# A change to a kernel

A Trainium2 kernel in raw Bass. Each change is traced through the code before it is run; then its result is given, and at the end why.

## The inputs

From the reference program:

~~~python
kernel_name = 'mk_macaron_d2_jaxref_r8_de8af8'
~~~

The reference program's inputs, by name, type and shape:

~~~text
L0_attn_xq: float32 [8, 512, 128]
L0_attn_time_mix_k: float32 [1, 1, 128]
L0_attn_time_mix_v: float32 [1, 1, 128]
L0_attn_time_mix_r: float32 [1, 1, 128]
L0_attn_time_mix_g: float32 [1, 1, 128]
L0_attn_time_decay: float32 [16]
L0_attn_time_faaaa: float32 [16]
L0_attn_W_r: float32 [128, 128]
L0_attn_W_k: float32 [128, 128]
L0_attn_W_v: float32 [128, 128]
L0_attn_W_g: float32 [128, 128]
L0_attn_W_o: float32 [128, 128]
L0_attn_ln_w: float32 [128]
L0_attn_ln_b: float32 [128]
L0_ffn_w_router: float32 [128, 8]
L0_ffn_w_gating: float32 [128, 8]
L0_ffn_w_gate: float32 [8, 128, 512]
L0_ffn_w_up: float32 [8, 128, 512]
L0_ffn_w_down: float32 [8, 512, 128]
L1_attn_w_qkv: float32 [3, 16, 8, 128]
L1_attn_w_o: float32 [128, 128]
L1_ffn_router_w: float32 [8, 128]
L1_ffn_router_b: float32 [8]
L1_ffn_expert_w: float32 [8, 128, 128]
L1_ffn_expert_b: float32 [8, 128]
~~~

## The kernel

This version passes the check below. Parts that the changes do not touch are left out, as marked.

~~~python
from contextlib import ExitStack
import concourse.bass as bass
import numpy as np
from concourse import mybir
F32 = mybir.dt.float32
F16 = mybir.dt.float16
I32 = mybir.dt.int32
BF16 = mybir.dt.bfloat16
ALU = mybir.AluOpType
ACT = mybir.ActivationFunctionType
AX_X = mybir.AxisListType.X
ds = bass.ds
P = 128
BANK = 512
# ... lines 15 to 24 left out
E_GROUP = 32
# ... lines 26 to 29 left out
NB, S, C = 8, 512, 128
SUB = S // P
# ... lines 32 to 34 left out
NG, HG = 4, 4
GC = HG * K
HR = P // HG
# ... lines 38 to 49 left out
    at, out = 0, {}
# ... lines 51 to 59 left out
HALF, HALF_N = columns([("ident", P), ("ones", P), ("k_hi", NG * P), ("k_lo", NG * P),
# ... lines 61 to 63 left out
def build(nc, x, ffn_router, ffn_w, lin, col, bias, con, half, big, out):
    with ExitStack() as ctx:
        def sb(name, cols, dt=F32):
            return ctx.enter_context(nc.sbuf_tensor(name, [P, cols], dt))
        def sem(name):
            return ctx.enter_context(nc.semaphore(name))
        psum = ctx.enter_context(nc.psum_tensor("psum", [P, 8 * BANK], F32))
        def bank(i, a=0, b=BANK):
            return psum[:, i * BANK + a:i * BANK + b]
# ... lines 73 to 77 left out
        causal_sb = sb("causal_sb", HG * P + HR, BF16)
# ... lines 79 to 169 left out
        e_bias = raw[:, S // 2:S // 2 + BANK // 2].bitcast(F16)
# ... lines 171 to 177 left out
        q_stack = [[t[:, g * S:(g + 1) * S] for g in range(NG)] for t in (carve(NG * S, F16), ffn_u[0][:, 0:NG * S])]
        k_stack = [[t[:, g * S:(g + 1) * S] for g in range(NG)] for t in (carve(NG * S, F16), ffn_u[0][:, NG * S:2 * NG * S])]
        neg_max = [carve(HG * SUB) for _ in range(2)]
        block_max = [carve(HG * SUB * SUB) for _ in range(2)]
# ... lines 182 to 213 left out
        def own_columns(n):
            return by(v_by_head[n], HG)[:, :, 0:C].rearrange("p r (g c) -> p r g c", g=NG)[:, :, :, 0:K]
        def stack_tile(t, odd, g, rows=slice(0, P), a=0, n=S):
            at = (odd * NG + g) * S + a
            return t[rows, at:at + n]
# ... lines 219 to 231 left out
        def xseq(t, b, before=0):
# ... lines 233 to 235 left out
        def by(t, n):
            return t.rearrange("p (n c) -> p n c", n=n)
# ... lines 238 to 267 left out
        def mark_others(engine):
            rank = e_rank.rearrange("p (q o e) -> p q o e", q=SUB, o=1).to_broadcast([P, SUB, P // E_GROUP, E])
            first = e_first.rearrange("p (q o c) -> p q o c", q=SUB, o=1).to_broadcast([P, SUB, P // E_GROUP, E])
            return engine.tensor_tensor(e_not.rearrange("p (q o c) -> p q o c", q=SUB, c=E_GROUP)[:, :, :, 0:E], first, rank, ALU.subtract)
# ... lines 272 to 287 left out
        for i, kind in enumerate(PHASES):
# ... lines 289 to 339 left out
        s_mqst = [sem(f"mq_stack_loaded{g}") for g in range(NG)]
        s_mkst = [sem(f"mk_stack_loaded{g}") for g in range(NG)]
        s_mmax = [sem(f"max_row_loaded{g}") for g in range(NG)]
        s_mTp, s_mTc, s_yraw, s_ytp, s_drec, s_ytok = [
            sem(n) for n in ("max_transposed", "max_copied", "weighted_values_copied", "weighted_values_transposed",
                             "denominator_rec", "attention_normed")]
        s_p1, s_p1used = sem("scores_by_query_in_psum"), sem("scores_by_query_used")
        s_p2, s_p2exp = sem("scores_by_key_in_psum"), sem("probs_ready")
        s_mjoin = sem("attention_maxima_joined")
        s_pmask, s_pvq = sem("probs_masked"), sem("probs_used")
        block = ctx.enter_context(nc.Block())
        PIECES = [[(0, 0)], [(1, 0)], [(2, 0), (3, 2 * P)]]
# ... lines 352 to 361 stand in the diff
        SCORED, USED = KT * NG, 2 * SUB
        @block.sync
        def _(sp):
# ... lines 365 to 371 left out
            sp.dma_start(half_sb[:, 0:half_first], half[:, 0:half_first]).then_inc(s_con1, 16)
# ... lines 373 to 383 left out
            sp.dma_start(half_sb[:, half_first:], half[:, half_first:HALF_LOADED]).then_inc(s_con, 16)
            before = BIG["queries_before"][0]
            for r in range(HG):
                rows = slice(r * HR, (r + 1) * HR)
                sp.dma_start(by(causal_sb[rows, 0:HG * P], HG), big[:, before:before + P].rearrange("(i k) q -> k i q", k=HR)).then_inc(s_causal, 16)
                sp.dma_start(causal_sb[rows, HG * P:HG * P + HR], big[0:HR, 0:HR]).then_inc(s_causal, 16)
# ... lines 390 to 395 left out
            def x_high(n, b):
                sp.wait_ge(s_xhi, n + SUB)
                sp.dma_start(by(xseq(x_hi, b), SUB), x_halves[:, 0:S], transpose=True).then_inc(s_xturn, 16)
            def x_low(n, b):
                sp.wait_ge(s_xlo, n + SUB)
                sp.dma_start(by(xseq(x_lo, b), SUB), x_halves[:, S:2 * S], transpose=True).then_inc(s_xturn, 16)
# ... lines 402 to 432 left out
            sp.dma_start(e_rows[0:E, :], half[0:E, EXPERT_ROWS:HALF_N]).then_inc(s_erows_in, 16)
# ... lines 434 to 438 left out
            for i in range(4):
                c = slice(i % 2 * BANK, (i % 2 + 1) * BANK)
# ... lines 441 to 447 left out
            def attention():
                sp.wait_ge(s_mset, 2)
                def q_load(b, g):
# ... lines 451 to 453 left out
                    sp.dma_start(q_stack[b % 2][g], stack_rows(q_parts, g)).then_inc(s_mqst[g], 16)
                def k_load(b, g):
# ... lines 456 to 458 left out
                    sp.dma_start(k_stack[b % 2][g], stack_rows(k_parts, g)).then_inc(s_mkst[g], 16)
                def max_rows(u):
                    b, g = u // NG, u % NG
                    sp.wait_ge(s_mTc, u + 1)
                    sp.dma_start(q_stack[b % 2][g][MAX_ROW:P:HR, :], max_row[0:HG * SUB, :]).then_inc(s_mmax[g], 16)
# ... lines 464 to 497 left out
        def _(pool):
# ... lines 499 to 506 left out
            pool.memset(by(x_hi[:], NB)[:, :, 0:XPAD], 0.0).then_inc(s_pool_const, 1)
            pool.memset(by(x_lo[:], NB)[:, :, 0:XPAD], 0.0).then_inc(s_pool_const, 1)
# ... lines 509 to 562 left out
            def moe(ph):
# ... lines 564 to 586 left out
                if use == 0:
# ... lines 588 to 593 left out
                    for v in v_aug:
                        pool.memset(by(v, SUB * H)[:, :, K:2 * K], 1.0).then_inc(s_mset, 1)
                    for t in block_max:
# ... lines 597 to 662 left out
            def attention(ph, start, rest):
                n0 = ph["n0"]
                zero = pool.to_reg(0.0)
                def mask(u, g, j):
# ... lines 667 to 669 left out
                    diagonals = by(probs[g % 2][i], HG)[:, :, at:at + P]
# ... lines 671 to 701 left out
            for ph in plan:
                if ph["kind"] == "F":
                    ffn(ph, (1, 2) if ph["i"] == 0 else (), True)
                elif ph["kind"] == "M":
# ... lines 706 to 709 left out
        def _(act):
# ... lines 711 to 718 left out
            def ffn(ph, start, rest):
# ... lines 720 to 740 left out
                def rwkv_distances(heads):
                    for h in heads:
# ... lines 743 to 833 left out
            def moe(ph, start, rest):
# ... lines 835 to 895 left out
                with act.Fori(1, NB // 2 - 1) as pair:
                    for odd in range(2):
                        body(2 * pair + odd, odd, True, True)
                body(NB - 2, 0, ph["next"], True)
                body(NB - 1, 1, ph["next"], False)
            def rwkv(ph, early=None, late=None):
# ... lines 902 to 912 left out
                def r_high(b, at=PROJ):
                    high(b, at, s_rp, s_rstk, by(r_parts, PARTS)[:, 0:2], s_rhi)
                def k_high(b, at=PROJ):
                    high(b, at, s_kp, s_krstk, by(kr_parts, PARTS)[:, 0:3:2], s_khi)
# ... lines 917 to 939 left out
                def widen_rstd(b):
                    act.wait_ge(s_grstd, b + 1)
                    g_wide, g_rstd = gn_set(b)[2], gn_set(b)[5]
                    act.activation(by(g_wide, SUB * H), over(g_rstd, SUB * H, K), ACT.Copy).then_inc(s_gwide, 1)
# ... lines 944 to 1001 left out
            def attention(ph, start, rest):
# ... lines 1003 to 1008 left out
                def q_high(b, at=7):
# ... lines 1010 to 1012 left out
                    act.activation(by(q_parts, 4)[:, 0:2], twice(at), ACT.Copy, scale=W_DOWN).then_inc(s_mqhi, 1)
                def k_high(b, at=7):
# ... lines 1015 to 1017 left out
                    act.activation(by(k_parts, 4)[:, 0:3:2], twice(at), ACT.Copy, scale=W_DOWN).then_inc(s_mkhi, 1)
                def exps(u, g, t, at):
                    i, r, pieces = TILES[t]
                    w = TILE_W[i]
                    act.wait_ge(s_p2, SCORED + KT * u + t + 1)
                    act.wait_ge(s_pvq, SUB * u + pieces[-1][0] + 1)
# ... lines 1024 to 1033 left out
                def v_copy(b, odd, at):
                    act.wait_ge(s_mvp, b + 1)
                    act.wait_ge(s_pvq, SUB * NG * (b - 1) + USED if not (isinstance(b, int) and b < 2) else USED)
                    act.activation(by(v_aug[odd], SUB * H)[:, :, 0:K], by(bank(at), SUB * H), ACT.Copy, scale=W_DOWN).then_inc(s_mv_in, 1)
# ... lines 1038 to 1143 left out
            for ph in plan:
                if ph["kind"] == "F":
                    ffn(ph, (1, 2) if ph["i"] == 0 else (), True)
                elif ph["kind"] == "M":
                    attention(ph, 0, True)
                elif ph["kind"] == "E":
# ... lines 1150 to 1153 left out
        def _(dve):
# ... lines 1155 to 1184 left out
            def ffn(ph, start, rest):
# ... lines 1186 to 1195 left out
                def shift_logits(r):
                    step(r, 1)
                    dve.tensor_reduce(lg_max, by(lg, 2 * SUB), AX_X, ALU.max).then_inc(s_rstep, 1)
                    step(r, 2)
                    dve.tensor_tensor(by(lg_shift, 2 * SUB), by(lg, 2 * SUB), over(lg_max, 2 * SUB, E), ALU.subtract).then_inc(s_lgs, 1)
                def exp_sums(r):
                    ex = lg_exp.rearrange("p (g s e) -> p g s e", g=SUB, s=2)
                    dve.wait_ge(s_exp, SUB * (r + 1))
                    dve.tensor_reduce(sm_sum, by(lg_exp, 2 * SUB), AX_X, ALU.add).then_inc(s_rstep, 1)
                    dve.tensor_tensor(by(cw_num, SUB), ex[:, :, 0], ex[:, :, 1], ALU.mult).then_inc(s_rstep, 1)
                def cw_sums(r):
# ... lines 1207 to 1209 left out
                    dve.tensor_reduce(cw_sum, by(cw_num, SUB), AX_X, ALU.add).then_inc(s_rstep, 1)
# ... lines 1211 to 1215 left out
                def cw_weights(r):
                    step(r, 8)
                    dve.scalar_tensor_tensor(by(cw_new, SUB), by(cw_num, SUB), 0.5 * W_DOWN, over(cw_rec, SUB, E), ALU.mult,
# ... lines 1219 to 1223 left out
                def hidden(c, q, k, first, opening=False):
                    dve.wait_ge(s_u, c + 1)
                    dve.wait_ge(s_s, c + 1)
                    if not (first and k < HSLOTS):
# ... lines 1228 to 1251 left out
                def rwkv_decay(j):
# ... lines 1253 to 1256 left out
                    part = by(w_intra[:, j * S:(j + 1) * S], HG)
# ... lines 1258 to 1260 left out
                def rwkv_weights(j, k):
                    if k == 0 and j == 0:
                        values = raw_("mixed")[:, 2 * C:3 * C]
                        dve.tensor_reduce(g_var[:, 0:H], by(values, H), AX_X, ALU.add).then_inc(s_vcen, 1)
                        dve.wait_ge(s_vcen, 1)
                        dve.scalar_tensor_tensor(by(values, H), over(g_var[:, 0:H], H, K), -1.0 / K, by(values, H), ALU.mult, ALU.add).then_inc(s_vcen, 1)
# ... lines 1267 to 1339 left out
                def body(b, last):
                    c, q = c0 + b * CHUNKS, q0 + b * E
                    static = isinstance(b, int)
                    first = static and b == 0
# ... lines 1344 to 1346 left out
                    for k in range(CHUNKS):
                        if not (last and k + 3 >= CHUNKS):
                            hidden(c + k + 3, q, k + 3, first and not f, opens_late(f, b) and k + 3 < CHUNKS)
                        if not (last and k + 2 >= CHUNKS):
                            h_low(c + k + 2, k + 2, opens_late(f, b) and k + 2 < CHUNKS)
                        if k == 1 and not first:
# ... lines 1353 to 1412 left out
            def moe(ph, start, rest):
# ... lines 1414 to 1417 left out
                def route(b):
                    dve.wait_ge(s_elg, b + 1)
                    dve.tensor_reduce(e_max, by(bank(7, 0, SUB * E), SUB), AX_X, ALU.max).then_inc(s_estep, 1)
                    step(b, 1)
                    dve.tensor_tensor(by(e_shift, SUB), by(bank(7, 0, SUB * E), SUB), over(e_max, SUB, E), ALU.subtract).then_inc(s_esh, 1)
                def first_of(b):
                    dve.wait_ge(s_erank, b + 1)
                    dve.wait_ge(s_enot, b)
                    dve.tensor_reduce(e_first, by(e_rank, SUB), AX_X, ALU.max).then_inc(s_efirst, 1)
# ... lines 1427 to 1433 left out
                def invert_sum(b):
                    dve.wait_ge(s_eexp, b + 1)
                    dve.tensor_reduce(e_sum, by(e_exp, SUB), AX_X, ALU.add).then_inc(s_estep, 1)
# ... lines 1437 to 1439 left out
                def pick_expert(t, k):
# ... lines 1441 to 1443 left out
                    experts = psum[:, at * BANK:(at + 2) * BANK]
                    dve.tensor_reduce(e_pick[:, k * P:(k + 1) * P], experts.rearrange("p (e c) -> p c e", e=E), AX_X, ALU.max).then_inc(s_epick, 1)
# ... lines 1446 to 1502 left out
            def rwkv(ph, early=None, late=None):
                n0 = ph["n0"]
                def r_weighed(b, at=PROJ):
                    dve.wait_ge(s_rhi, b + 1)
                    dve.wait_ge(s_av, SUB * b)
                    dve.tensor_tensor(by(seq(r_decay, b % 2), SUB), by(bank(at), SUB),
                                      w_query.rearrange("p (o i) -> p o i", o=1).to_broadcast([P, SUB, P]), ALU.mult).then_inc(s_rdec, 1)
                def weigh_keys(u, n, at=KV):
# ... lines 1511 to 1514 left out
                    dve.tensor_tensor(by(k_w[n], H), by(bank(at, 0, C), H), over(w_key, H, K), ALU.mult).then_inc(s_kw, 1)
# ... lines 1516 to 1525 left out
                def weigh(u, n):
                    dve.wait_ge(s_attp, u + 1)
                    dve.wait_ge(s_av, u + 3)
                    dve.tensor_tensor(att[n % 2], psum[:, ATT * BANK:(ATT + HG) * BANK], w_intra, ALU.mult).then_inc(s_attw, 1)
# ... lines 1530 to 1615 left out
            def attention(ph, start, rest):
                n0 = ph["n0"]
                def q_low(b, at=7):
                    dve.wait_ge(s_mqhi, b + 1)
                    dve.scalar_tensor_tensor(q_parts[:, 2 * S:3 * S], bank(at), W_DOWN, q_parts[:, 0:S], ALU.mult, ALU.subtract).then_inc(s_mqlo, 1)
                def k_low(b, at=7):
                    dve.wait_ge(s_mkhi, b + 1)
# ... lines 1623 to 1641 stand in the diff
                        dve.wait_ge(s_p1used, QT * (u + 1) + 2)
                        if u > 1:
                            dve.wait_ge(s_mTp, u - 1)
                        dve.tensor_reduce(neg_max[g % 2].rearrange("p (r c a) -> p r a c", r=HG, c=2), block_max[g % 2].rearrange("p (r a c s) -> p r a c s", r=HG, a=2, c=2),
                                          AX_X, ALU.min).then_inc(s_mjoin, 1)
# ... lines 1647 to 1649 left out
                def normalise(u, b, g, odd):
                    dve.wait_ge(s_ytp, u + 1)
                    cols = bank(6).rearrange("p (q r c) -> p q r c", q=SUB, r=HG)
                    dve.reciprocal(by(den_rec, SUB * HG), by(bank(6), SUB * HG)[:, :, K:K + 1]).then_inc(s_drec, 1)
# ... lines 1654 to 1671 left out
                for u in range(2):
                    for n in range(QT):
                        maxima(u, u, n)
                begin(dve, ph["i"])
                def body(b):
                    odd, u, before, more = b % 2, NG * b, b > 0, b < NB - 1
                    nx, bx = n0 + SUB * b + LEAD, (b + 2) % NB
                    maxima(u + 2, 2, 0)
                    maxima(u + 2, 2, 1)
                    maxima(u + 2, 2, 2)
                    maxima(u + 2, 2, 3)
                    maxima(u + 2, 2, 4)
# ... lines 1684 to 1690 stand in the diff
                    maxima(u + 3, 3, 1)
# ... lines 1692 to 1698 stand in the diff
                    normalise(u, b, 0, odd)
                    spread(nx)
                    if before:
                        out_low(b - 1, 4)
# ... lines 1703 to 1705 left out
                    if more:
                        maxima(u + 4, 0, 1)
                        maxima(u + 4, 0, 2)
                        maxima(u + 4, 0, 3)
                        maxima(u + 4, 0, 4)
                    if before:
                        add(b - 1, 7)
# ... lines 1713 to 1719 stand in the diff
                        maxima(u + 5, 1, 1)
# ... lines 1721 to 1727 stand in the diff
                for b in range(NB):
                    body(b)
                moe(nxt, (0, 1), False)
                moe(nxt, (2, "spread"), False)
# ... lines 1732 to 1743 left out
            for ph in plan:
                if ph["kind"] == "F":
                    ffn(ph, (1, 3, 2) if ph["i"] == 0 else (), True)
                elif ph["kind"] == "M":
                    attention(ph, 0, True)
                elif ph["kind"] == "E":
# ... lines 1750 to 1753 left out
        def _(pe):
# ... lines 1755 to 1760 left out
            def keep_warm(n, at):
                for _ in range(4 * n):
                    pe.matmul(bank(at, 0, P), ident16, ident16, start=True, stop=True)
            def three(dst, lhs, rhs, first=True, last=True):
                pe.matmul(dst, lhs[0], rhs[0], start=first, stop=False)
                pe.matmul(dst, lhs[0], rhs[1], start=False, stop=False)
                return pe.matmul(dst, lhs[1], rhs[0], start=False, stop=last)
            def ffn(ph, start, rest):
# ... lines 1769 to 1782 left out
                def gate(c, k, b, first):
                    if not first:
                        pe.wait_ge(s_s, c - 1)
                    three(bank(k % 2), part(ffn_g, k), [xseq(t, b) for t in (x_hi, x_lo)]).then_inc(s_g, 1)
                def up(c, k, b, first):
                    if not first:
                        pe.wait_ge(s_h, c - 1)
                    three(bank(5 + k % 2), part(ffn_u, k), [xseq(t, b) for t in (x_hi, x_lo)]).then_inc(s_u, 1)
                def down(c, q, k, opening):
# ... lines 1792 to 1797 left out
                    for n in range(SUB):
                        dst = bank(2 + e % 2, n * P, (n + 1) * P)
                        cols = slice(n * P, (n + 1) * P)
                        pe.matmul(dst, h_hi[r][:, cols], hi, start=k % FC == 0 and n == 0, stop=False, skip_group_check=True)
                        pe.matmul(dst, h_hi[r][:, cols], lo, start=False, stop=False, skip_group_check=True)
                        ins = pe.matmul(dst, h_lo[r][:, cols], hi, start=False, stop=k % FC == FC - 1 and n == SUB - 1, skip_group_check=True)
                    ins.then_inc(s_hfree, 1)
                if 1 in start:
                    if f == 0:
                        pe.wait_ge(s_con1, 48)
                        keep_warm(8, 7)
                        prep_transpose(n0, 4)
                        keep_warm(6, 7)
# ... lines 1811 to 1867 left out
            def moe(ph, start, rest):
# ... lines 1869 to 1875 left out
                def logits(b, s, n):
# ... lines 1877 to 1879 left out
                    pe.matmul(by(bank(7, 0, SUB * E), SUB), ones, router_bias, start=True, stop=True)
                    for q in range(SUB):
                        dst, (hi, lo), (w_hi, w_lo) = bank(7, q * E, (q + 1) * E), parts(s + q), ecols(E * C, E * C + E)
                        pe.matmul(dst, hi, w_hi, start=False, stop=False, skip_group_check=True)
                        pe.matmul(dst, hi, w_lo, start=False, stop=False, skip_group_check=True)
                        ins = pe.matmul(dst, lo, w_hi, start=False, stop=True, skip_group_check=True)
                    ins.then_inc(s_elg, 1)
                def products(t, s, halves=range(2)):
# ... lines 1888 to 1891 left out
                    for half_of in halves:
                        a = half_of * BANK
                        three(bank(2 * expert_banks(t) + half_of), parts(s), ecols(a, a + BANK))
                def bias_and_others(b, tiles, odd):
# ... lines 1896 to 1899 left out
                    for i, k in enumerate(tiles):
                        for half_of in range(2):
                            rows = slice((2 * i + half_of) * E_GROUP, (2 * i + half_of + 1) * E_GROUP)
                            ins = pe.matmul(bank(2 * expert_banks(b * SUB + k) + half_of), e_out[odd][rows, k * P:(k + 1) * P], e_bias[rows, :],
                                            start=False, stop=True, skip_group_check=True)
# ... lines 1905 to 1918 left out
                if use and start:
# ... lines 1920 to 1924 left out
                    if what in range(2 * SUB):
                        k = what // 2
                        if k < 2:
                            pe.wait_ge(s_p1used, QT * UNITS + 1 + k)
# ... lines 1929 to 1941 left out
                def body(b, odd, first, more):
                    nx, sx = n0 + SUB * b + LEAD, SUB * b + LEAD
                    for k in range(SUB):
                        if not (first and k < 2):
# ... lines 1946 to 1952 left out
                            if k == 0 and not more and ph["next"] == ("M",):
                                pe.wait_ge(s_esh, b + 1)
                                keep_warm(3, 7)
# ... lines 1956 to 1958 left out
                            elif k % 2:
                                bias_and_others(b0 + b, (k - 1, k), odd)
                        if k == (1 if first or use and b == 1 else 2) and more:
# ... lines 1962 to 1973 left out
            def rwkv(ph, early=None, late=None):
# ... lines 1975 to 1986 left out
                def r_rest(b, at=PROJ):
                    pe.wait_ge(s_rhi, b + 1)
                    pe.wait_ge(s_rdec, b + 1)
                    pe.matmul(bank(at), minus, r_parts[:, 0:S], start=False, stop=True, skip_group_check=True).then_inc(s_rrest, 1)
# ... lines 1991 to 1993 left out
                def k_rest(b, at=PROJ):
                    pe.wait_ge(s_khi, b + 1)
                    pe.matmul(bank(at), minus, kr_parts[:, 0:S], start=False, stop=True, skip_group_check=True).then_inc(s_krest, 1)
                def weighed_keys(b, n):
                    return (SUB - 1) * b + min(n, SUB - 1)
                def keys_values(u, b, n, at=KV):
# ... lines 2000 to 2003 left out
                    first = C if n == SUB - 1 else 0
                    w = [[t[:, C + first:3 * C] for t in mix_w[m]] for m in range(2)]
                    chunk = [[xchunk(t, b, n, m) for t in (x_hi, x_lo)] for m in range(2)]
                    three(bank(at, first, 2 * C), chunk[0], w[0], True, False)
                    three(bank(at, first, 2 * C), chunk[1], w[1], False, True).then_inc(s_kv, 1)
                def state_product(u, b, n, at=KV):
                    pe.wait_ge(s_vbyh, u + 1)
                    pe.wait_ge(s_kw, weighed_keys(b, n) + 1)
                    for g in range(NG):
                        rows = slice(g * GC, (g + 1) * GC)
                        ins = pe.matmul(bank(at, 2 * C, 3 * C)[rows], k_w[n][:, rows], own_columns(n).rearrange("p r g c -> p g r c"), start=True, stop=True)
                    ins.then_inc(s_stp, 1)
                def scores(u, b, n, odd):
# ... lines 2017 to 2021 left out
                    for g in range(NG):
                        for r in range(HG):
                            rows = slice(r * HR, (r + 1) * HR)
                            ins = pe.matmul(bank(ATT + r, g * P, (g + 1) * P), stack_tile(kr_stack, odd, g, rows, n * P, P),
                                            stack_tile(r_stack, odd, g, rows, n * P, P), start=True, stop=True)
                    ins.then_inc(s_attp, 1)
                def outputs(u, b, n):
# ... lines 2029 to 2031 left out
                    else:
                        pe.wait_ge(s_state, (SUB - 1) * b + n)
                        pe.wait_ge(s_rdec, b + 1)
                        for g in range(NG):
                            rows = slice(g * GC, (g + 1) * GC)
                            pe.matmul(bank(Y, n * P, (n + 1) * P)[rows], state[n][:, rows], r_decay[:, ds((b % 2) * S + n * P, P)], start=True, stop=False)
# ... lines 2038 to 2107 left out
                keep_warm(4, KV)
# ... lines 2109 to 2152 left out
                with pe.Fori(1, NB // 2 - 1) as pair:
                    for odd in range(2):
                        body(2 * pair + odd, odd, 2, True, True)
# ... lines 2156 to 2162 left out
            def attention(ph, start, rest):
# ... lines 2164 to 2172 left out
                def v_proj(b, at, parts=range(SUB)):
                    for n in parts:
                        ins = three(bank(at, n * P, (n + 1) * P), [xchunk(t, b, n, 0) for t in (x_hi, x_lo)], wv)
                    if parts[-1] == SUB - 1:
                        ins.then_inc(s_mvp, 1)
# ... lines 2178 to 2180 left out
                def head(r):
                    return slice(r * HR, (r + 1) * HR)
                def by_key(u, b, g, t, odd, at):
                    i, r, pieces = TILES[t]
                    if t == 0:
                        pe.wait_ge(s_mmax[g], 16 * (b + 1))
                    if KT * u + t > 2:
                        pe.wait_ge(s_p2exp, KT * u + t)
                    for j, col in pieces:
                        ins = pe.matmul(bank(at, col, col + S - j * P), k_stack[odd][g][head(r), j * P:(j + 1) * P], q_stack[odd][g][head(r), j * P:S],
# ... lines 2191 to 2216 stand in the diff
                    w = S - j * P
                    if j == 0:
                        pe.wait_ge(s_ytok, u)
                        pe.wait_ge(s_mv_in, b + 1)
# ... lines 2221 to 2241 left out
                if start == 1:
                    for c, n in ((s_p1used, 2), (s_p2exp, 2), (s_p2, SCORED), (s_pvq, USED)):
# ... lines 2244 to 2252 left out
                if not rest:
                    return
                nxt = plan[ph["i"] + 1]
                pe.wait_ge(s_causal, 16 * 2 * HG)
# ... lines 2257 to 2273 stand in the diff
                by_key(0, 0, 0, 0, 0, 7)
# ... lines 2275 to 2281 stand in the diff
                    odd, u, before, more = b % 2, NG * b, b > 0, b < NB - 1
                    if before:
# ... lines 2284 to 2290 stand in the diff
                    if before:
                        pe.wait_ge(s_p2exp, KT * u + 3)
# ... lines 2293 to 2299 stand in the diff
                    pe.wait_ge(s_p2exp, KT * u + 5)
                    by_key(u, b, 0, 4, odd, 5)
                    pe.wait_ge(s_mTc, u + 2)
                    by_key(u, b, 0, 5, odd, 7)
                    by_query(u + 2, 2, 2, odd)
# ... lines 2305 to 2307 left out
                    by_key(u, b, 0, 7, odd, 5)
                    by_query(u + 2, 2, 3, odd)
                    if more:
                        pe.wait_ge(s_p2exp, KT * u + 8)
                        q_proj(b + 1, 7)
                        pe.wait_ge(s_p2exp, KT * u + 9)
                        k_proj(b + 1, 4)
                    by_query(u + 2, 2, 4, odd)
                    pe.wait_ge(s_p2exp, KT * u + 10)
                    by_key(u, b, 0, 8, odd, 5)
                    if before:
# ... lines 2319 to 2332 stand in the diff
                        pe.wait_ge(s_p2exp, KT * u + 9)
                    by_key(u, b, 0, 10, odd, 4)
                    by_key(u, b, 0, 11, odd, 5)
                    if before:
                        transpose_values(u - 1)
# ... lines 2338 to 2344 stand in the diff
                    pe.wait_ge(s_p2exp, KT * u + 14)
                    by_key(u + 1, b, 1, 1, odd, 5)
                    pe.wait_ge(s_mTc, u + 3)
                    by_key(u + 1, b, 1, 2, odd, 7)
                    weighted_values(u, b, 0, odd, 0)
                    by_key(u + 1, b, 1, 3, odd, 4)
                    by_query(u + 3, 3, 3, odd)
                    by_key(u + 1, b, 1, 4, odd, 5)
                    weighted_values(u, b, 0, odd, 1)
                    by_key(u + 1, b, 1, 5, odd, 7)
                    by_query(u + 3, 3, 4, odd)
                    by_key(u + 1, b, 1, 6, odd, 4)
                    by_key(u + 1, b, 1, 7, odd, 5)
# ... lines 2358 to 2376 stand in the diff
                    if before:
                        pe.wait_ge(s_p2exp, KT * (u + 2) + 3)
                        transpose_out(b - 1, 1 - odd, 4)
                    pe.wait_ge(s_p2exp, KT * (u + 2) + 4)
# ... lines 2381 to 2384 left out
                    if more:
                        by_query(u + 4, 0, 2, 1 - odd)
# ... lines 2387 to 2392 left out
                    if more:
                        pe.wait_ge(s_p2exp, KT * (u + 2) + 6)
                        v_proj(b + 1, 7)
# ... lines 2396 to 2403 left out
                    if more:
                        by_query(u + 4, 0, 3, 1 - odd)
# ... lines 2406 to 2408 left out
                        pe.wait_ge(s_esh, NB + 1)
                    by_key(u + 2, b, 2, 8, odd, 7)
                    weighted_values(u + 1, b, 1, odd, 2)
                    weighted_values(u + 1, b, 1, odd, 3)
                    by_key(u + 2, b, 2, 9, odd, 4)
                    if more:
                        by_query(u + 4, 0, 4, 1 - odd)
                    by_key(u + 2, b, 2, 10, odd, 5)
# ... lines 2417 to 2431 stand in the diff
                        pe.wait_ge(s_p2exp, KT * (u + 2) + 11)
                    by_key(u + 3, b, 3, 1, odd, 7)
                    by_key(u + 3, b, 3, 2, odd, 4)
# ... lines 2435 to 2442 left out
                    if more:
                        by_query(u + 5, 1, 1, 1 - odd)
                    pe.wait_ge(s_p2exp, KT * (u + 3) + 4)
                    by_key(u + 3, b, 3, 3, odd, 7)
# ... lines 2447 to 2453 stand in the diff
                        pe.wait_ge(s_mTc, u + 5)
                    else:
                        pe.wait_ge(s_eout, NB + 1)
                    by_key(u + 3, b, 3, 5, odd, 5)
                    if more:
                        by_query(u + 5, 1, 2, 1 - odd)
# ... lines 2460 to 2463 left out
                    if more:
                        by_query(u + 5, 1, 3, 1 - odd)
                    weighted_values(u + 2, b, 2, odd, 1)
                    weighted_values(u + 2, b, 2, odd, 2)
                    weighted_values(u + 2, b, 2, odd, 3)
                    by_key(u + 3, b, 3, 9, odd, 7)
                    if not more:
                        moe(nxt, (0, "bias 0"), False)
                        moe(nxt, (0, 2), False)
# ... lines 2473 to 2480 stand in the diff
                    body(b)
                moe(nxt, (0, 3), False)
                moe(nxt, (0, "bias 1"), False)
# ... lines 2484 to 2498 left out
            for ph in plan:
                if ph["kind"] == "F":
                    ffn(ph, (1, 2) if ph["i"] == 0 else (), True)
                elif ph["kind"] == "M":
                    attention(ph, 0, True)
                elif ph["kind"] == "E":
# ... lines 2505 to 2507 left out
def shape_constants():
# ... lines 2509 to 2511 left out
    same = (c[:, None] // K == c[None, :] // K)
# ... lines 2513 to 2517 left out
    con["row_head"][c, c // HR] = 1.0
    con["max_row"][MAX_ROW::HR] = M_UP
# ... lines 2520 to 2524 left out
    half = {n: np.zeros((P, w), np.float16) for n, (_, w) in HALF.items()}
    half["ident"][:] = np.eye(P)
    for e in range(E):
        half["pick_expert"][[e, E + e], e * P:(e + 1) * P] = 1.0
    half["ones"][:] = 1.0
    group = np.arange(GC)
    for name, parts in (("k_hi", (0, 2)), ("k_lo", (1,)), ("q_hi", (0, 1)), ("q_lo", (2,))):
        for g in range(NG):
            for part in parts:
                half[name][g * GC + group, g * P + group // K * HR + part * K + group % K] = 1.0
    after = np.where(c[None, :] > c[:, None], NEG_BIG, 0.0)
    big = np.concatenate([np.eye(P), after, after.T], axis=1)
    return (np.concatenate([con[n] for n in CON], axis=1), np.concatenate([half[n] for n in HALF], axis=1), big.astype(mybir.dt.np(BF16)))
def lay_out(v):
    def rows(a):
        return np.broadcast_to(a.reshape(1, -1), (P, a.size))
    con, half, big = shape_constants()
# ... lines 2542 to 2547 left out
    col = dict(mix=np.stack([v["L0_attn_time_mix_" + n].reshape(C) for n in "rkvg"], axis=1),
               decay_row=np.repeat(v["L0_attn_time_decay"], K)[:, None], ln_w=v["L0_attn_ln_w"][:, None], ln_b=v["L0_attn_ln_b"][:, None],
               decay=rows(v["L0_attn_time_decay"]), bonus=rows(v["L0_attn_time_faaaa"]))
    bias = np.concatenate([v["L1_ffn_expert_b"].reshape(E * C), v["L1_ffn_router_b"]])
    return dict(x=x, ffn_router=np.concatenate([v["L0_ffn_w_router"], v["L0_ffn_w_gating"]], axis=1),
                ffn_w=np.concatenate([v["L0_ffn_w_gate"], v["L0_ffn_w_up"], down], axis=2),
                lin=np.concatenate([lin[n] for n in LIN], axis=1), col=np.concatenate([col[n] for n in COL], axis=1),
                bias=np.stack([bias, bias]), con=con, half=half, big=big)
# ... lines 2556 to 2567 left out
~~~

## The check

Each version is built for the chip and then run in the instruction-level simulator with its race detector on. The run must end, and the outputs must be finite and agree with the reference within bounds. A version can fail by a data race, a semaphore race, a deadlock, NaN or inf, wrong values, a read of memory that it has not written, or a refusal by the build. The simulator fills memory that was never written with NaN and refuses most reads of bytes that still belong to an earlier tile.

## Change 1, to the kernel above

~~~diff
--- before.py
+++ after.py
@@ -352,10 +352,12 @@
         TILES = [(i, r, pieces) for i, pieces in enumerate(PIECES) for r in range(HG)]
         KT = len(TILES)
         UNITS = NB * NG
-        QT = 6
+        QT = 5
         OPENED = 4
         def query_tile(n):
-            return (2, 0)[n % 2], ([(i, i, 1, a * P) for a, i in enumerate((0, 2, 1, 3))], [(1, 0, 1, 0), (3, 0, 3, P)], [(2, 0, 2, 0)])[n // 2]
+            return (2, 0)[n % 2], ([(i, i, 1, a * P) for a, i in enumerate((0, 2, 1, 3))], [(1, 0, 1, 0), (3, 0, 3, P)])[n // 2]
+        def query_banks(u, n):
+            return 2 * ((QT * u + n) % 2)
         DIAGONAL, ONE_THREE, TWO = slice(0, SUB * SUB, SUB + 1), slice(11, 15), slice(4, 5)
         def stack_rows(parts, g):
             return by(parts[g * GC:(g + 1) * GC, :], PARTS)
@@ -1623,19 +1625,21 @@
                     dve.scalar_tensor_tensor(k_parts[:, S:2 * S], bank(at), W_DOWN, k_parts[:, 0:S], ALU.mult, ALU.subtract).then_inc(s_mklo, 1)
                 def maxima(u, g, n):
                     dve.wait_ge(s_p1, QT * u + n + 1)
-                    r = query_tile(n)[0]
-                    pair = psum[:, 2 * (n % 2) * BANK:2 * (n % 2 + 1) * BANK]
-                    heads = by(block_max[g % 2], HG)[:, r:r + 2]
+                    at = query_banks(u, n)
+                    pair = psum[:, at * BANK:(at + 2) * BANK]
+                    if n < QT - 1:
+                        r = query_tile(n)[0]
+                        heads = by(block_max[g % 2], HG)[:, r:r + 2]
                     if n < 2:
                         if u > 1:
                             dve.wait_ge(s_mjoin, u - 1)
                         dve.tensor_reduce(heads[:, :, DIAGONAL], pair.rearrange("p (r j k) -> p r j k", r=2, j=SUB), AX_X, ALU.max,
                                           negate=True).then_inc(s_p1used, 1)
-                    elif n < 4:
+                    elif n < QT - 1:
                         dve.tensor_reduce(heads[:, :, ONE_THREE], pair.rearrange("p (r j k) -> p r j k", r=2, j=SUB), AX_X, ALU.max,
                                           negate=True).then_inc(s_p1used, 1)
                     else:
-                        dve.tensor_reduce(heads[:, :, TWO], pair.rearrange("p (r o k) -> p r o k", r=2, o=1)[:, :, :, 0:2 * P], AX_X, ALU.max,
+                        dve.tensor_reduce(by(block_max[g % 2], HG)[:, :, TWO], pair.rearrange("p (r o k) -> p r o k", r=HG, o=1), AX_X, ALU.max,
                                           negate=True).then_inc(s_p1used, 1)
                     if n == QT - 1:
                         dve.wait_ge(s_mset, SUB + 4)
@@ -1684,7 +1688,6 @@
                     if more:
                         q_low(b + 1, 7)
                         k_low(b + 1, 4)
-                    maxima(u + 2, 2, 5)
                     maxima(u + 3, 3, 0)
                     if before:
                         normalise(u - 1, b - 1, 3, 1 - odd)
@@ -1692,7 +1695,6 @@
                     maxima(u + 3, 3, 2)
                     maxima(u + 3, 3, 3)
                     maxima(u + 3, 3, 4)
-                    maxima(u + 3, 3, 5)
                     prep_bn(nx, SUB * bx)
                     if more:
                         maxima(u + 4, 0, 0)
@@ -1713,7 +1715,6 @@
                     if not more:
                         moe(nxt, (0, "invert"), False)
                     if more:
-                        maxima(u + 4, 0, 5)
                         maxima(u + 5, 1, 0)
                     normalise(u + 1, b, 1, odd)
                     if more:
@@ -1721,7 +1722,6 @@
                         maxima(u + 5, 1, 2)
                         maxima(u + 5, 1, 3)
                         maxima(u + 5, 1, 4)
-                        maxima(u + 5, 1, 5)
                     normalise(u + 2, b, 2, odd)
                     if not more:
                         moe(nxt, (0, 0), False)
@@ -2191,26 +2191,35 @@
                                         start=True, stop=True)
                     ins.then_inc(s_p2, 1)
                 def by_query(u, g, n, odd):
-                    first, pieces = query_tile(n)
+                    at0 = query_banks(u, n)
                     if n == 0:
                         pe.wait_ge(s_mqst[g], 16 * (u // NG + 1))
                         pe.wait_ge(s_mkst[g], 16 * (u // NG + 1))
                     pe.wait_ge(s_p1used, QT * u + n + 1)
+                    if n == QT - 1:
+                        for m in range(2):
+                            for x in range(2):
+                                rows, at = head(2 * x + m), 2 * m * P
+                                ins = pe.matmul(bank(at0 + x, at, at + 2 * P), q_stack[odd][g][rows, 2 * P:3 * P], k_stack[odd][g][rows, 0:2 * P],
+                                                start=m == 0, stop=m == 1, skip_group_check=True)
+                        ins.then_inc(s_p1, 1)
+                        return
+                    first, pieces = query_tile(n)
                     for m, (i, k, w, at) in enumerate(pieces):
                         for x in range(2):
                             rows = head(first + x)
-                            ins = pe.matmul(bank(2 * (n % 2) + x, at, at + w * P), q_stack[odd][g][rows, i * P:(i + 1) * P],
+                            ins = pe.matmul(bank(at0 + x, at, at + w * P), q_stack[odd][g][rows, i * P:(i + 1) * P],
                                             k_stack[odd][g][rows, k * P:(k + w) * P], start=m == 0, stop=n > 1 and m == len(pieces) - 1,
                                             skip_group_check=True)
                     if n > 1:
                         ins.then_inc(s_p1, 1)
-                def causal(n):
-                    first = query_tile(n)[0]
+                def causal(u, n):
+                    first, at0 = query_tile(n)[0], query_banks(u, n)
                     for i in range(HG):
                         for x in range(2):
                             rows = head(first + x)
                             each_sub = causal_sb[rows, HG * P:HG * P + HR].rearrange("p (o k) -> p o k", o=1).to_broadcast([HR, SUB, HR])
-                            ins = pe.matmul(by(bank(2 * n + x), SUB)[:, :, i * HR:(i + 1) * HR], causal_sb[rows, i * P:(i + 1) * P], each_sub,
+                            ins = pe.matmul(by(bank(at0 + x), SUB)[:, :, i * HR:(i + 1) * HR], causal_sb[rows, i * P:(i + 1) * P], each_sub,
                                             start=False, stop=i == HG - 1, skip_group_check=True)
                     ins.then_inc(s_p1, 1)
                 def weighted_values(u, b, g, odd, j):
@@ -2257,17 +2266,17 @@
                 for n in range(2):
                     pe.wait_ge(s_epick, NS - 1 + n)
                     by_query(0, 0, n, 0)
-                    causal(n)
+                    causal(0, n)
                 pe.wait_ge(s_epick, NS + 1)
                 for n in range(2, QT):
-                    v_proj(0, 7, (n - 2,))
+                    v_proj(0, 7, range(n - 2, SUB if n == QT - 1 else n - 1))
                     keep_warm(1, 6)
                     by_query(0, 0, n, 0)
                 by_query(1, 1, 0, 0)
-                causal(0)
+                causal(1, 0)
                 max_rows(0, 0, 5)
                 by_query(1, 1, 1, 0)
-                causal(1)
+                causal(1, 1)
                 for n in range(2, 4):
                     by_query(1, 1, n, 0)
                     keep_warm(2, 6)
@@ -2275,7 +2284,6 @@
                 by_key(0, 0, 0, 1, 0, 4)
                 by_query(1, 1, 4, 0)
                 by_key(0, 0, 0, 2, 0, 5)
-                by_query(1, 1, 5, 0)
                 pe.wait_ge(s_p2exp, 4)
                 by_key(0, 0, 0, 3, 0, 4)
                 def body(b):
@@ -2284,7 +2292,7 @@
                         by_key(u, b, 0, 0, odd, 7)
                         by_key(u, b, 0, 1, odd, 4)
                     by_query(u + 2, 2, 0, odd)
-                    causal(0)
+                    causal(u + 2, 0)
                     if before:
                         by_key(u, b, 0, 2, odd, 5)
                     by_query(u + 2, 2, 1, odd)
@@ -2293,7 +2301,7 @@
                     else:
                         pe.wait_ge(s_p2exp, 3)
                     max_rows(u + 1, 1, 7)
-                    causal(1)
+                    causal(u + 2, 1)
                     if before:
                         pe.wait_ge(s_p2exp, KT * u + 4)
                         by_key(u, b, 0, 3, odd, 4)
@@ -2319,14 +2327,13 @@
                         weighted_values(u - 1, b - 1, 3, 1 - odd, 1)
                         weighted_values(u - 1, b - 1, 3, 1 - odd, 2)
                         weighted_values(u - 1, b - 1, 3, 1 - odd, 3)
-                    by_query(u + 2, 2, 5, odd)
                     by_query(u + 3, 3, 0, odd)
                     if more:
                         pe.wait_ge(s_mqlo, b + 2)
                     else:
                         pe.wait_ge(s_p2exp, KT * u + 8)
                     by_key(u, b, 0, 9, odd, 7)
-                    causal(0)
+                    causal(u + 3, 0)
                     if more:
                         pe.wait_ge(s_mklo, b + 2)
                     else:
@@ -2338,7 +2345,7 @@
                     pe.wait_ge(s_p2exp, KT * u + 12)
                     max_rows(u + 2, 2, 7)
                     by_query(u + 3, 3, 1, odd)
-                    causal(1)
+                    causal(u + 3, 1)
                     pe.wait_ge(s_p2exp, KT * u + 13)
                     by_key(u + 1, b, 1, 0, odd, 4)
                     by_query(u + 3, 3, 2, odd)
@@ -2358,19 +2365,18 @@
                     weighted_values(u, b, 0, odd, 2)
                     weighted_values(u, b, 0, odd, 3)
                     by_key(u + 1, b, 1, 8, odd, 7)
-                    by_query(u + 3, 3, 5, odd)
                     by_key(u + 1, b, 1, 9, odd, 4)
                     by_key(u + 1, b, 1, 10, odd, 5)
                     if more:
                         by_query(u + 4, 0, 0, 1 - odd)
-                        causal(0)
+                        causal(u + 4, 0)
                     by_key(u + 1, b, 1, 11, odd, 7)
                     if more:
                         by_query(u + 4, 0, 1, 1 - odd)
                     by_key(u + 2, b, 2, 0, odd, 4)
                     by_key(u + 2, b, 2, 1, odd, 5)
                     if more:
-                        causal(1)
+                        causal(u + 4, 1)
                     transpose_values(u)
                     pe.wait_ge(s_p2exp, KT * (u + 1) + 14)
                     max_rows(u + 3, 3, 7)
@@ -2417,15 +2423,13 @@
                     if before:
                         pe.wait_ge(s_p2exp, KT * (u + 2) + 11)
                         out_proj(b - 1, 7)
-                    if more:
-                        by_query(u + 4, 0, 5, 1 - odd)
                     pe.wait_ge(s_p2exp, KT * (u + 2) + 12)
                     by_key(u + 2, b, 2, 11, odd, 4)
                     pe.wait_ge(s_p2exp, KT * (u + 2) + 13)
                     by_key(u + 3, b, 3, 0, odd, 5)
                     if more:
                         by_query(u + 5, 1, 0, 1 - odd)
-                        causal(0)
+                        causal(u + 5, 0)
                     if before:
                         pe.wait_ge(s_mout, b)
                     else:
@@ -2447,7 +2451,7 @@
                     if not more:
                         moe(nxt, (0, 0), False)
                     if more:
-                        causal(1)
+                        causal(u + 5, 1)
                     pe.wait_ge(s_p2exp, KT * (u + 3) + 5)
                     by_key(u + 3, b, 3, 4, odd, 4)
                     if more:
@@ -2473,8 +2477,6 @@
                     if more:
                         by_query(u + 5, 1, 4, 1 - odd)
                     by_key(u + 3, b, 3, 10, odd, 4)
-                    if more:
-                        by_query(u + 5, 1, 5, 1 - odd)
                     by_key(u + 3, b, 3, 11, odd, 5)
                     transpose_values(u + 2)
                 for b in range(NB):
~~~

### Trace

1. Hunks in order.
- `QT` 6→5. `query_tile` loses its third kind. `query_banks(u, n)` returns 2*((5u+n)%2).
- `maxima` (DVE): the pair now comes from `query_banks`. The last tile reduces all four heads into `TWO` of `block_max`.
- DVE body: the calls with n=5 go (units u+2..u+5).
- `by_query` (PE): the banks come from `query_banks`. A new n=4 branch writes four heads into two banks. `causal` takes u.
- PE prologue: `v_proj` parts are redistributed, `causal(u, n)` is passed, `by_query(1, 1, 5, 0)` goes.
- PE body: `causal` gets its unit and the four n=5 `by_query` calls go.
- Semaphores touched: `s_p1`, `s_p1used`, and through them `s_mjoin`, `s_mTp`.

2. Does the bank rotation still agree with the waits? The global tile is t=5u+n and the pair is 2*(t%2). Unit 0 uses pairs 0,2,0,2,0 and unit 1 uses 2,0,2,0,2. `pe.wait_ge(s_p1used, QT * u + n + 1)`, with the opening 2 from `(s_p1used, 2)`, lets t in once tile t-2 is used. For t=5 the need is 6, which is 2 plus tiles 0..3, and tile 3 used pair 2. For t=82 (u=16, n=2) the need is 83, so tile 80 is done, and it shares pair 0. The DVE uses the same function with the same u, and `causal(u, n)` accumulates where its `by_query` started. This closes.

3. Does the odd `QT` break the hand-over to the MoE? `pe.wait_ge(s_p1used, QT * UNITS + 1 + k)` has QT*UNITS=160. k=0 needs 161, so tile 158 (pair 0) is used. k=1 needs 162, so tile 159 (pair 2) is used. With 6 the last two tiles, 190 and 191, had the same parities. Closed by the evenness of 160.

4. Are the `s_p1` counts right? Tiles with n<2 increment in `causal`, n=2,3 in `if n > 1`, and n=4 once before `return`. That is five per unit, and `dve.wait_ge(s_p1, QT * u + n + 1)` matches.

5. Does the new reduce place heads correctly? The matmul puts `head(2 * x + m)` at bank at0+x, column 256m. Over 1024 columns split as r=4 by 256, r=2x+m, so r is the head. The source is `pair.rearrange("p (r o k) -> p r o k", r=HG, o=1)`, shape [128,4,1,256]. The target is `by(block_max[g % 2], HG)[:, :, TWO]`, shape [128,4,1]. `heads` is bound only for n<4 and is used only there. The values agree with the old tiles 4 and 5, which covered heads 2,3 and 0,1.

6. Can the second write in a bank accumulate stale data? m=0 has `start=m == 0` and writes all 128 query partitions, so it clears the whole bank on four quadrants. m=1 has `start=False` on columns 256..511, where the bits are clear, and overwrites. In issue order this gives the right numbers.

7. Which row tiles write which bank in that branch? `head(r)` is `slice(r * HR, (r + 1) * HR)` with HR=32, so each head is its own row tile of the array, at 0, 32, 64, 96. Unit 0, n=4, at0=0 issues:
- m=0, x=0: head 0 (rows 0-31) → bank 0, columns 0-255, start.
- m=0, x=1: head 2 (rows 64-95) → bank 1, columns 0-255, start.
- m=1, x=0: head 1 (rows 32-63) → bank 0, columns 256-511.
- m=1, x=1: head 3 (rows 96-127) → bank 1, columns 256-511.
Bank 0 thus receives two row tiles, 0 and 32, over all partitions, and bank 1 receives 64 and 96. No wait stands between the first and third matmuls: the only waits precede the loops, and the only increment is on the last `ins`.

8. Does the PE queue order keep the two apart? The Trainium skill's TensorE page says matmuls in distinct row groups run concurrently with starts about 4 ns apart. In-order start and completion does not separate them. A 256-column matmul streams for over 100 ns, so head 1 writes bank 0 while head 0 still does. The Trainium skill's PSUM page says different row tiles may not access one bank at the same time, and that such writes into one bank × quadrant raise a collision or give wrong sums. Disjoint columns do not help, because the conflict is by bank and quadrant.

9. Was that already so in the old code? Old tiles wrote `bank(2 * (n % 2) + x, ...)` from `head(first + x)`: within a tile each bank had exactly one head. `causal` uses that same head for that bank. Tile t+2, with other heads, waits for the DVE to have consumed t. `by_key` tiles carry one `r` each, and the second piece of `[(2, 0), (3, 2 * P)]` keeps it. RWKV `scores` writes `bank(ATT + r, ...)`, one bank per head. So two row tiles unsynchronised in one bank is new with the n=4 branch.

10. Remaining places. `v_proj` parts are range(0,1), range(1,2), range(2,4), so all four are covered and the last raises `s_mvp`. The joins now follow n=4: unit u+2 needs `s_mTp` ≥ u+1, unit u+3 needs u+2 (`max_rows(u + 1, 1, 7)` is issued early in the body), unit u+4 needs u+3 (`max_rows(u + 2, 2, 7)`) and unit u+5 needs u+4 (`max_rows(u + 3, 3, 7)`). Each such `max_rows` is issued on the PE before the n=4 query of its waiting unit, so no cycle shows. The inside of `max_rows` is left out.

11. Weighing. Counts, parity, layout and joins hold. The fault is the n=4 tile: heads 0 and 1 in one bank, and heads 2 and 3 in the other, from different row tiles with nothing between them. It is met first in the prologue at `by_query(0, 0, 4, 0)` and recurs in every unit. The expected failure is a PSUM bank conflict reported as a race. The residual doubt is whether the detector distinguishes row tiles of one engine.

Verdict before the run: it fails with a data race (chance of passing: 17 in 100).

### Result

The version failed with a data race.

~~~text
PsumBankConflict: PSUM bank conflict (core 0): PE WRITE(psum) and the earlier PE WRITE(psum) both use PSUM bank 0, partitions 0-31, and nothing orders them: the earlier instruction is PE instruction #11691 and engine PE is only synchronized with PE instructions through #11669. PSUM collision: two Tensor Engine matmuls from different row tiles (stationary operands at SBUF partitions 0 and 32, tiling mode 32x128) write the same PSUM bank quadrant (partitions 0-127 and 0-127) without ordering. The PE array runs different row tiles of one tiling mode concurrently; on trn2 this is NRT error 1004 (PSUM_COLLISION) at 4 or more fp32 columns per matmul and silently wrong sums at 1-2 columns.
Prior Instruction I-19643 :  PE Matmult wait:S[scores_by_query_used]>=5 out=[dt.float32@psum_set:[[4096, 128], [1, 256]]] in=[dt.float16@scratch_set+25480:[[52880, 32], [1, 256]], dt.float16@scratch_set+23688:[[52880, 32], [1, 128]]] start_tensor_calc=True stop_tensor_calc=False tile_size=(32, 128) tile_position=(0, 0) 
Current Instruction I-19645 :  PE Matmult out=[dt.float32@psum_set+256:[[4096, 128], [1, 256]]] in=[dt.float16@scratch_set+1717640:[[52880, 32], [1, 256]], dt.float16@scratch_set+1715848:[[52880, 32], [1, 128]]] start_tensor_calc=False stop_tensor_calc=True tile_size=(32, 128) tile_position=(32, 0) 
~~~

## Trying a fix

Steps 7 to 9 found it: instructions I-19643 (head 0, tile_position (0, 0)) and I-19645 (head 1, (32, 0)) both write bank 0, unordered. Four heads share two banks, so a PE completion wait must separate `m == 0` from `m == 1`; this orders bank 1 too.

~~~diff
--- before.py
+++ after.py
@@ -347,4 +347,5 @@
         s_p2, s_p2exp = sem("scores_by_key_in_psum"), sem("probs_ready")
         s_mjoin = sem("attention_maxima_joined")
+        s_prow = sem("first_heads_scored")
         s_pmask, s_pvq = sem("probs_masked"), sem("probs_used")
         block = ctx.enter_context(nc.Block())
@@ -2199,8 +2200,12 @@
                     if n == QT - 1:
                         for m in range(2):
+                            if m == 1:
+                                pe.wait_ge(s_prow, 2 * (u + 1))
                             for x in range(2):
                                 rows, at = head(2 * x + m), 2 * m * P
                                 ins = pe.matmul(bank(at0 + x, at, at + 2 * P), q_stack[odd][g][rows, 2 * P:3 * P], k_stack[odd][g][rows, 0:2 * P],
                                                 start=m == 0, stop=m == 1, skip_group_check=True)
+                                if m == 0:
+                                    ins.then_inc(s_prow, 1)
                         ins.then_inc(s_p1, 1)
                         return
~~~

Each unit adds two to `s_prow`, one per first-half matmul, and the PE waits for 2 * (u + 1) before heads 1 and 3. Units run in order, so both earlier writes have completed and no cycle arises. `s_p1` still rises once per tile. The risks are the kernel's total of semaphores, which left-out lines hide, and a later fault in left-out waits tied to the old six tiles. Both seem smaller than the certainty of the closed conflict. Chance of passing: 82 in 100.

The patched version passed the check.

The run confirms that the wait on `s_prow` orders both banks in every unit, that the added semaphore fits, and that the five-tile counts and joins behind the conflict hold; the patched version was not run on a chip. The patch cures the fault and keeps the change. It gives up the overlap of heads 1 and 3 with heads 0 and 2: no other matmul stands between the halves. No other printed place needs mending.

## Why change 1 failed

The deciding rule is on the Trainium skill's PSUM page: different row tiles may not write one PSUM bank at once, and disjoint columns do not help. Before the change each bank had one head within a tile, and the heads and the banks both followed n % 2, so a reused bank got the same head again, after the wait on `s_p1used`. A chip would fail too: that page reports error 1004 at four or more columns per matmul, and these write 256.

The trace in hindsight. The forecast was right. Steps 7 and 8 decided it, and step 11 named the first site, `by_query(0, 0, 4, 0)`, which fits the wait value 5 in the message. Recomputed, the t-2 reuse, 160 for the MoE hand-over, five increments per unit, and the head layout r=2x+m all hold. Step 9 has a false sentence, that in the old code tile t+2 came "with other heads": there the heads and the banks both followed n % 2 and `QT` was even, so pair 0 always held heads 2 and 3 and pair 2 always held heads 0 and 1. A reused pair gets other heads only in the new code, at n=4 and across units, and there the wait on `s_p1used` orders the tiles. The conclusion of step 9 stands. Step 10 rested partly on left-out lines: the inside of `max_rows`, where `s_mTp` is likely raised, is not printed. The result settles step 11's doubt: the detector does distinguish row tiles of one engine. The patched version keeps the bank rotation, the five-tile count and the head layout, and its pass supports steps 2 to 5.

To carry over. When a change lets matmuls of different row tiles write one PSUM bank, list the row tile, bank and output partitions of each matmul. Two row tiles of one tiling mode that write the same bank and quadrant must be ordered, for example by a wait on the first one's completion, or write separate banks; disjoint columns and a shared queue are not enough.
